# Projection phase of the GAT kernel: two row tiles of Wh per PSUM bank and one evacuation copy per bank, with the dependent semaphore counts

A Trainium2 kernel in raw Bass, reviewed for correctness before it was run.

## The reference

~~~python
import numpy as np
import jax
import jax.numpy as jnp
def _softmax(x, axis=-1):
    return jax.nn.softmax(x, axis=axis)
def _gelu(x):
    return jax.nn.gelu(x, approximate=True)
def _silu(x):
    return jax.nn.silu(x)
def _sigmoid(x):
    return jax.nn.sigmoid(x)
def _layernorm(x, axis=-1, eps=1e-05):
    m = jnp.mean(x, axis=axis, keepdims=True)
    v = jnp.var(x, axis=axis, keepdims=True)
    return (x - m) / jnp.sqrt(v + eps)
def _scatter_add(tgt, idx, src, axis=0):
    return tgt.at[idx].add(src)
def _segment_sum(src, seg, n):
    return jax.ops.segment_sum(src, seg, n)
kernel_name = 'mk_adj_resnorm_d1_adj_r2_d9d0b1'
def setup_inputs(seed: int=0):
    np.random.seed(seed)
    _w = jnp.asarray
    def _rec_inputs():
        import jax
        import jax.numpy as jnp
        _gk = jax.random.key(seed)
        x = -0.0005207 + 1.001 * jax.random.normal(jax.random.fold_in(_gk, 1), (8192, 128), jnp.float32)
        _a = jax.random.bernoulli(jax.random.fold_in(_gk, 2), 0.000488281, (8192, 8192))
        _a = jnp.logical_or(_a, jnp.swapaxes(_a, -1, -2))
        _a = jnp.logical_or(_a, jnp.eye(8192, dtype=bool))
        _af = _a.astype(jnp.float32)
        adj = _af
        return (x, adj)
    x, adj = _rec_inputs()
    def _L0_gnn_setup():
        import jax, jax.numpy as jnp
        import numpy as np
        NEG_INF = -9000000000000000.0
        NEG_SLOPE = 0.2
        key = jax.random.key(seed)
        k1, k2, k3, k4 = jax.random.split(key, 4)
        N, d_in, d_out = (4096, 128, 128)
        x = jax.random.normal(k1, (N, d_in), dtype=jnp.float32)
        adj = jax.random.randint(k2, (N, N), 0, 2).astype(jnp.float32)
        W = jax.random.normal(k3, (d_in, d_out), dtype=jnp.float32) * (1.0 / np.sqrt(d_in))
        a = jax.random.normal(k4, (2 * d_out,), dtype=jnp.float32) * (1.0 / np.sqrt(2 * d_out))
        return {'x': x, 'adj': adj, 'W': W, 'a': a}
    _L0_gnn_all = _L0_gnn_setup()
    _L0_gnn_in = {k: v for k, v in _L0_gnn_all.items() if k in ('W', 'a')}
    del _L0_gnn_all
    return {'x': x, 'adj': adj, 'L0_gnn_W': _L0_gnn_in['W'], 'L0_gnn_a': _L0_gnn_in['a']}
def reference(x, adj, L0_gnn_W, L0_gnn_a):
    import jax
    import jax.numpy as jnp
    def _L0_gnn_ref(x, adj, W, a):
        import jax, jax.numpy as jnp
        import numpy as np
        NEG_INF = -9000000000000000.0
        NEG_SLOPE = 0.2
        d_out = W.shape[1]
        Wh = x @ W
        e_src = Wh @ a[:d_out]
        e_dst = Wh @ a[d_out:]
        e = jax.nn.leaky_relu(e_src[:, None] + e_dst[None, :], NEG_SLOPE)
        N = Wh.shape[0]
        mask = (adj > 0) | jnp.eye(N, dtype=bool)
        e = jnp.where(mask, e, NEG_INF)
        alpha = jax.nn.softmax(e, axis=1)
        h = alpha @ Wh
        return h
    x = _layernorm(x + _L0_gnn_ref(x, adj, L0_gnn_W, L0_gnn_a), axis=-1)
    return x
_drawn_inputs = setup_inputs
def setup_inputs(seed=0):
    import zlib
    import numpy as np
    out = dict(_drawn_inputs(seed))
    spreads = {}
    factors = {}
    for name, (base, spread) in spreads.items():
        noise = np.random.default_rng([zlib.crc32(name.encode()), seed]).standard_normal(out[name].shape)
        drawn = base * np.exp(spread * noise) if base else spread * noise
        out[name] = jnp.asarray(drawn.astype(out[name].dtype))
    for name, factor in factors.items():
        out[name] = (out[name] * factor).astype(out[name].dtype)
    return out
~~~

## The kernel before

This version passed the check below.

~~~python
import concourse.bass as bass
from concourse import mybir
from contextlib import ExitStack
def gat_resnorm_kernel(nc: bass.Bass, x_dram: bass.AP, adj_dram: bass.AP, w_dram: bass.AP, a_dram: bass.AP,
                       out_dram: bass.AP):
    fp32 = mybir.dt.float32
    i32 = mybir.dt.int32
    u8 = mybir.dt.uint8
    ALU = mybir.AluOpType
    ACT = mybir.ActivationFunctionType
    AX = mybir.AxisListType
    P = 128
    N, D = x_dram.shape
    SLOPE = 0.2
    EPS = 1e-5
    RT = N // P
    G = 4
    GR = G * P
    NG = RT // G
    CH = 1024
    CT = CH // P
    NC = N // CH
    PAIR = 2 * CT
    NP = NC // 2
    AR = 4
    MR = 2
    PK = 4
    TR = 2
    PR = 4
    LEAD = TR - 1
    BC = CT // PK
    XT = 4
    X_PIECES = [0, 1, 2, 4, 8, NG]
    DE = D + 1
    VC = 8
    RHO_AT = 8
    RANGE = 40.0
    TINY = 1e-30
    LOW = -1e30
    MASK_SCALE = 2.0 ** -23
    x_tiles = x_dram.rearrange("(g p a) d -> p g a d", p=P, a=G)
    out_tiles = out_dram.rearrange("(g p a) d -> p g a d", p=P, a=G)
    adj_tiles = adj_dram.rearrange("(g p a) j -> p g a j", p=P, a=G)
    ctx = ExitStack()
    with ctx:
        def sb(name, shape, dt):
            return ctx.enter_context(nc.sbuf_tensor(name, shape, dt))
        def sem(name):
            return ctx.enter_context(nc.semaphore(name))
        adj_sb = sb("adj_sb", [P, AR, G, CH], fp32)
        mask_sb = sb("mask_sb", [P, MR, G, CH], u8)
        rho = sb("rho", [P, GR], fp32)
        whv = sb("whv", [P, RT, D + 2], fp32)
        pt = sb("pt", [P, PR, GR], fp32)
        x_sb = sb("x_sb", [P, NG, G, D], fp32)
        xt = sb("xt", [P, XT, GR], fp32)
        w_ext = sb("w_ext", [P, D + 2], fp32)
        wt = sb("wt", [P, D], fp32)
        a_sb = sb("a_sb", [P, 2], fp32)
        ident = sb("ident", [P, P], fp32)
        st = sb("st", [P, 2, RT], fp32)
        tmax_p = sb("tmax_p", [P, 1], fp32)
        tneg_p = sb("tneg_p", [P, 1], fp32)
        tneg = sb("tneg", [P, 1], fp32)
        wide = sb("wide", [P, 1], i32)
        above = sb("above", [P, RT], fp32)
        den = sb("den", [P, G], fp32)
        tmax = sb("tmax", [P, 1], fp32)
        shift8 = sb("shift8", [P, 1], fp32)
        shift2 = sb("shift2", [P, 1], fp32)
        q = sb("q", [P, RT], fp32)
        v = sb("v", [P, RT], fp32)
        rho_col = sb("rho_col", [P, RT], fp32)
        rho_next = sb("rho_next", [P, G], fp32)
        diag = sb("diag", [P, NG, G, 1], fp32)
        top = sb("top", [P, RT], fp32)
        self_num = sb("self_num", [P, RT], fp32)
        num = sb("num", [P, G, DE], fp32)
        rden = sb("rden", [P, G], fp32)
        y = sb("y", [P, G, D], fp32)
        stats = sb("stats", [P, G, 6], fp32)
        mv = sb("mv", [P, G, 2], fp32)
        eps_sb = sb("eps_sb", [P, 1], fp32)
        std = sb("std", [P, G], fp32)
        rstd = sb("rstd", [P, G], fp32)
        o_sb = sb("o_sb", [P, G, D], fp32)
        e_row = adj_sb[:, 0:2, :, :].rearrange("p s g c -> p (s g c)")
        t_row = adj_sb[:, 2:4, :, :].rearrange("p s g c -> p (s g c)")
        t_next = sb("t_next", [P, G], fp32)
        w_t = sb("w_t", [P, 2], fp32)
        w_self = sb("w_self", [P, 2], fp32)
        w_max = sb("w_max", [P, 3], fp32)
        w_exp = sb("w_exp", [P, 1], fp32)
        w_add = sb("w_add", [P, 1], fp32)
        w_den = sb("w_den", [P, 3], fp32)
        w_px = sb("w_px", [P, D], fp32)
        w_pxt = sb("w_pxt", [P, D], fp32)
        w_y = sb("w_y", [P, D], fp32)
        w_o = sb("w_o", [P, D], fp32)
        w_mean = sb("w_mean", [P, 2], fp32)
        w_sq = sb("w_sq", [P, D], fp32)
        w_var = sb("w_var", [P, 1], fp32)
        w_std = sb("w_std", [P, 2], fp32)
        tr = [ctx.enter_context(nc.psum_tensor(f"tr{k}", [P, 512], fp32)) for k in range(TR)]
        acc = [ctx.enter_context(nc.psum_tensor(f"acc{a}", [P, 512], fp32)) for a in range(G)]
        rho_ps = ctx.enter_context(nc.psum_tensor("rho_ps", [P, 512], fp32))
        tr_mask = [[t[:, :].bitcast(u8).rearrange("p (i h) -> p i h", h=PK)[:, :, h] for h in range(PK)] for t in tr]
        x_in = [sem(f"x_in{k}") for k in range(len(X_PIECES) - 1)]
        w_in = sem("w_in")
        a_in = sem("a_in")
        diag_in = sem("diag_in")
        adj_in = [sem(f"adj_in{k}") for k in range(AR)]
        zeroed = sem("zeroed")
        ident_ready = sem("ident_ready")
        consts_ready = sem("consts_ready")
        wt_psum = sem("wt_psum")
        wt_ready = sem("wt_ready")
        wa_psum = sem("wa_psum")
        wext_ready = sem("wext_ready")
        xt_psum = sem("xt_psum")
        xt_ready = sem("xt_ready")
        wh_psum = sem("wh_psum")
        st_ready = sem("st_ready")
        tmaxp_ready = sem("tmaxp_ready")
        tmax_ready = sem("tmax_ready")
        shift_ready = sem("shift_ready")
        v_ready = sem("v_ready")
        q_ready = sem("q_ready")
        above_ready = sem("above_ready")
        rhocol_ready = sem("rhocol_ready")
        tneg_step = sem("tneg_step")
        tnegp_ready = sem("tnegp_ready")
        tneg_ready = sem("tneg_ready")
        wide_ready = sem("wide_ready")
        self_step = sem("self_step")
        ones_ready = sem("ones_ready")
        whv_ready = sem("whv_ready")
        rho_next_ready = sem("rho_next_ready")
        rho_psum = sem("rho_psum")
        rho_ready = sem("rho_ready")
        mask_ready = sem("mask_ready")
        tr_ready = sem("tr_ready")
        pt_ready = sem("pt_ready")
        pt_used = sem("pt_used")
        acc_ready = sem("acc_ready")
        acc_taken = sem("acc_taken")
        den_ready = sem("den_ready")
        rden_ready = sem("rden_ready")
        y_ready = sem("y_ready")
        stats_ready = sem("stats_ready")
        var_ready = sem("var_ready")
        std_ready = sem("std_ready")
        rstd_ready = sem("rstd_ready")
        o_ready = sem("o_ready")
        o_out = sem("o_out")
        w_tnext_ready = sem("w_tnext_ready")
        w_spread = sem("w_spread")
        w_trow_ready = sem("w_trow_ready")
        w_free = sem("w_free")
        w_in_adj = sem("w_in_adj")
        w_own = sem("w_own")
        w_scores = sem("w_scores")
        w_nums = sem("w_nums")
        w_tr = sem("w_tr")
        w_copied = sem("w_copied")
        w_mult = sem("w_mult")
        w_px_ready = sem("w_px_ready")
        w_pxt_psum = sem("w_pxt_psum")
        w_pxt_ready = sem("w_pxt_ready")
        w_h = sem("w_h")
        w_var_ready = sem("w_var_ready")
        w_std_ready = sem("w_std_ready")
        w_o_ready = sem("w_o_ready")
        w_out = sem("w_out")
        block = ctx.enter_context(nc.Block())
        @block.sync
        def _(sp):
            def load_adj(g, c):
                sp.dma_start(adj_sb[:, c % AR, :, :],
                             adj_tiles[:, bass.ds(g, 1), :, c * CH:(c + 1) * CH]).then_inc(adj_in[c % AR], 16)
            def store(g):
                sp.wait_ge(o_ready, g + 1)
                sp.dma_start(out_tiles[:, bass.ds(g, 1), :, :], o_sb[:, :, :]).then_inc(o_out, 16)
            for k in range(len(X_PIECES) - 1):
                r = slice(X_PIECES[k], X_PIECES[k + 1])
                sp.dma_start(x_sb[:, r, :, :], x_tiles[:, r, :, :]).then_inc(x_in[k], 16)
            for c in range(NC):
                if c >= AR:
                    sp.wait_ge(mask_ready, (c - AR + 1) * G)
                load_adj(0, c)
            with sp.Fori(1, NG) as g:
                for c in range(NC):
                    sp.wait_ge(mask_ready, g * (NC * G) + (c - AR + 1) * G)
                    load_adj(g, c)
                store(g - 1)
            store(NG - 1)
            sp.wait_ge(o_out, 16 * NG)
            sp.wait_ge(wide_ready, 1)
            is_wide = sp.value_load(wide[0:1, 0:1], min_val=0, max_val=1)
            with sp.If(is_wide > 0):
                with sp.Fori(0, NG) as g:
                    for a in range(G):
                        sp.wait_ge(w_free, g * G + (a + 1))
                        sp.dma_start(e_row, adj_tiles[:, bass.ds(g, 1), a, :]).then_inc(w_in_adj, 16)
                        sp.wait_ge(w_o_ready, g * G + (a + 1))
                        sp.dma_start(out_tiles[:, bass.ds(g, 1), a, :], w_o[:, :]).then_inc(w_out, 16)
                sp.wait_ge(w_out, 16 * RT)
        @block.gpsimd
        def _(pool):
            nc.gpsimd.memset(ident[:, :], 0.0).then_inc(zeroed, 1)
            pool.wait_ge(zeroed, 1)
            nc.gpsimd.affine_select(out=ident[:, :], in_=ident[:, :], compare_op=ALU.not_equal, fill=1.0, base=0,
                                    pattern=[[-1, P]], channel_multiplier=1).then_inc(ident_ready, 1)
            with nc.allow_non_contiguous_dma(reason="the diagonal of adj"):
                for a in range(G):
                    pool.dma_start(diag[:, :, a, :],
                                   bass.AP(tensor=adj_dram.tensor, offset=a * (N + 1),
                                           ap=[[G * (N + 1), P], [GR * (N + 1), NG], [1, 1]])).then_inc(diag_in, 16)
            pool.wait_ge(tmaxp_ready, 1)
            nc.gpsimd.partition_all_reduce(tmax[:, :], tmax_p[:, :], P,
                                           bass.bass_isa.ReduceOp.max).then_inc(tmax_ready, 1)
            pool.wait_ge(acc_taken, RT)
            pool.wait_ge(ones_ready, 1)
            pool.wait_ge(v_ready, 1)
            for k in range(0, RT, VC):
                piece = whv[:, k:k + VC, 0:DE]
                nc.gpsimd.tensor_tensor(piece, piece, v[:, k:k + VC].unsqueeze(2).broadcast_to([P, VC, DE]),
                                        ALU.mult).then_inc(whv_ready, 1)
            pool.wait_ge(tnegp_ready, 1)
            nc.gpsimd.partition_all_reduce(tneg[:, :], tneg_p[:, :], P,
                                           bass.bass_isa.ReduceOp.max).then_inc(tneg_ready, 1)
        @block.scalar
        def _(act):
            act.dma_start(w_ext[:, 0:D], w_dram).then_inc(w_in, 16)
            with nc.allow_non_contiguous_dma(reason="a_src and a_dst as columns"):
                act.dma_start(a_sb[:, :], a_dram.rearrange("(k p) -> p k", p=P)).then_inc(a_in, 16)
            def copy_xt(g):
                act.wait_ge(xt_psum, g + 1)
                if g >= XT:
                    act.wait_ge(wh_psum, (g - XT + 1) * G)
                nc.scalar.copy(xt[:, g % XT, :], tr[g % TR][:, :]).then_inc(xt_ready, 1)
            for g in range(NG - G):
                copy_xt(g)
            act.wait_ge(adj_in[0], 16)
            for a in range(G):
                copy_xt(NG - G + a)
                nc.scalar.activation(mask_sb[:, 0, a, :], adj_sb[:, 0, a, :].bitcast(i32), ACT.Relu,
                                     scale=MASK_SCALE).then_inc(mask_ready, 1)
            def mask(g, c, first):
                act.wait_ge(adj_in[c % AR], g * (16 * NC // AR) + 16 * (c // AR + 1))
                if not (first and c < MR):
                    act.wait_ge(tr_ready, g * (NC * BC) + (c - MR + 1) * BC)
                nc.scalar.activation(mask_sb[:, c % MR, :, :], adj_sb[:, c % AR, :, :].bitcast(i32),
                                     ACT.Relu, scale=MASK_SCALE).then_inc(mask_ready, G)
            def std_of(g):
                act.wait_ge(var_ready, g + 1)
                nc.scalar.activation(std[:, :], mv[:, :, 1], ACT.Sqrt, bias=eps_sb[:, :]).then_inc(std_ready, 1)
            act.wait_ge(shift_ready, 1)
            act.wait_ge(st_ready, 1)
            nc.scalar.activation(v[:, :], st[:, 1, :], ACT.Exp, bias=shift2[:, :], scale=SLOPE).then_inc(v_ready, 1)
            act.wait_ge(above_ready, 1)
            nc.scalar.activation(rho_col[:, :], above[:, :], ACT.Exp, scale=-(1.0 - SLOPE)).then_inc(rhocol_ready, 1)
            nc.scalar.activation(q[:, :], st[:, 1, :], ACT.Exp, bias=shift8[:, :],
                                 scale=1.0 - SLOPE).then_inc(q_ready, 1)
            act.wait_ge(consts_ready, 1)
            for c in range(1, NC):
                mask(0, c, True)
            with act.Fori(1, NG) as g:
                for c in range(NC):
                    mask(g, c, False)
                    if c == 2:
                        std_of(g - 1)
            std_of(NG - 1)
            act.wait_ge(wide_ready, 1)
            is_wide = act.value_load(wide[0:1, 0:1], min_val=0, max_val=1)
            with act.If(is_wide > 0):
                with act.Fori(0, RT) as r:
                    act.wait_ge(w_scores, r + 1)
                    nc.scalar.activation(e_row, e_row, ACT.Exp, bias=w_max[:, 2:3], accum_out=w_den[:, 0:1])
                    nc.scalar.activation(w_exp[:, :], w_self[:, 1:2], ACT.Exp, bias=w_max[:, 2:3]).then_inc(w_nums, 1)
                    for k in range(RT):
                        act.wait_ge(w_tr, r * RT + (k + 1))
                        if k >= PR:
                            act.wait_ge(w_mult, r * RT + (k - PR + 1))
                        nc.scalar.copy(pt[:, k % PR, 0:P], tr[k % TR][:, 0:P]).then_inc(w_copied, 1)
                    act.wait_ge(w_pxt_psum, r + 1)
                    nc.scalar.copy(w_pxt[:, :], tr[0][:, 0:P]).then_inc(w_pxt_ready, 1)
                    act.wait_ge(w_var_ready, r + 1)
                    nc.scalar.activation(w_std[:, 0:1], w_var[:, :], ACT.Sqrt, scale=1.0 / D,
                                         bias=eps_sb[:, :]).then_inc(w_std_ready, 1)
        @block.vector
        def _(dve):
            nc.vector.memset(eps_sb[:, :], EPS).then_inc(consts_ready, 1)
            dve.wait_ge(wt_psum, 1)
            nc.vector.tensor_copy(wt[:, :], rho_ps[:, 0:D]).then_inc(wt_ready, 1)
            dve.wait_ge(w_in, 16)
            dve.wait_ge(wa_psum, 1)
            nc.vector.tensor_copy(w_ext[:, D:D + 2], acc[0][:, 0:2]).then_inc(wext_ready, 1)
            with dve.Fori(0, NG) as g:
                for a in range(G):
                    dve.wait_ge(wh_psum, g * G + (a + 1))
                    nc.vector.tensor_copy(whv[:, bass.ds(g * G + a, 1), :].rearrange("p t d -> p (t d)"),
                                          acc[a][:, 0:D + 2]).then_inc(acc_taken, 1)
            dve.wait_ge(acc_taken, RT)
            nc.vector.reduce_max(tmax_p[:, :], whv[:, :, D + 1], AX.X).then_inc(tmaxp_ready, 1)
            nc.vector.tensor_copy(st[:, :, :], whv[:, :, D:D + 2].rearrange("p t k -> p k t")).then_inc(st_ready, 1)
            dve.wait_ge(st_ready, 1)
            nc.vector.memset(whv[:, :, D:D + 1], 1.0).then_inc(ones_ready, 1)
            dve.wait_ge(tmax_ready, 1)
            nc.vector.tensor_scalar(shift8[:, :], tmax[:, :], -(1.0 - SLOPE), None, ALU.mult)
            nc.vector.tensor_scalar(shift2[:, :], tmax[:, :], -SLOPE, None, ALU.mult).then_inc(shift_ready, 1)
            nc.vector.tensor_scalar(above[:, :], st[:, 0, :], tmax[:, :], 0.0, ALU.add, ALU.max).then_inc(above_ready, 1)
            dve.wait_ge(q_ready, 1)
            def copy_rho(g):
                dve.wait_ge(rho_psum, g + 1)
                if not isinstance(g, int) or g > 0:
                    dve.wait_ge(pt_ready, g * RT)
                nc.vector.tensor_copy(rho[:, :], rho_ps[:, :]).then_inc(rho_ready, 1)
            def stage_rho(g):
                nc.vector.tensor_copy(rho_next[:, :], rho_col[:, bass.ds(g * G, G)]).then_inc(rho_next_ready, 1)
            def self_loops():
                dve.wait_ge(rhocol_ready, 1)
                nc.vector.tensor_tensor(top[:, :], rho_col[:, :], q[:, :], ALU.max).then_inc(self_step, 1)
                dve.wait_ge(self_step, 1)
                dve.wait_ge(diag_in, 16 * G)
                nc.vector.scalar_tensor_tensor(out=self_num[:, :], in0=diag.rearrange("p g a o -> p (g a o)"),
                                               scalar=0.0, in1=top[:, :],
                                               op0=ALU.is_le, op1=ALU.mult).then_inc(self_step, 1)
            def span_of_t():
                nc.vector.tensor_reduce(tneg_p[:, :], st[:, 1, :], AX.X, ALU.min).then_inc(tneg_step, 1)
                dve.wait_ge(tneg_step, 1)
                nc.vector.tensor_scalar(tneg_p[:, :], tneg_p[:, :], -1.0, None, ALU.mult).then_inc(tnegp_ready, 1)
            def numerators(g, p, k, first):
                n = g * RT + p * PAIR + k
                if k == 0:
                    dve.wait_ge(rho_ready, g + 1)
                if k % PK == 0:
                    dve.wait_ge(tr_ready, g * (NC * BC) + p * (2 * BC) + (k // PK + 1))
                if not isinstance(p, int) or k >= PR:
                    dve.wait_ge(pt_used, g * (RT - 1) + p * PAIR + (k - PR + 1))
                elif k == PR - 1 and not first:
                    dve.wait_ge(acc_ready, g * G)
                elif not first:
                    dve.wait_ge(pt_used, (g - 1) * (RT - 1) + (RT + k - PR + 1))
                nc.vector.scalar_tensor_tensor(
                    out=pt[:, k % PR, :], in0=rho[:, :], scalar=q[:, bass.ds(p * PAIR + k, 1)],
                    in1=tr_mask[k // PK % TR][k % PK], op0=ALU.max, op1=ALU.min).then_inc(pt_ready, 1)
            def take_sums(g):
                for a in range(G):
                    dve.wait_ge(acc_ready, g * G + (a + 1))
                    nc.vector.scalar_tensor_tensor(
                        out=num[:, a, :], in0=whv[:, bass.ds(g * G + a, 1), 0:DE].rearrange("p t d -> p (t d)"),
                        scalar=self_num[:, bass.ds(g * G + a, 1)], in1=acc[a][:, 0:DE],
                        op0=ALU.mult, op1=ALU.add).then_inc(acc_taken, 1)
            def invert_denominators(g):
                dve.wait_ge(acc_taken, g * G + (RT + G))
                nc.vector.tensor_scalar(den[:, :], num[:, :, D], TINY, None, ALU.max).then_inc(den_ready, 1)
                dve.wait_ge(den_ready, g + 1)
                nc.vector.reciprocal(rden[:, :], den[:, :]).then_inc(rden_ready, 1)
            def add_residual(g):
                dve.wait_ge(rden_ready, g + 1)
                for a in range(G):
                    nc.vector.scalar_tensor_tensor(out=y[:, a, :], in0=num[:, a, 0:D], scalar=rden[:, a:a + 1],
                                                   in1=x_sb[:, bass.ds(g, 1), a, :].rearrange("p g d -> p (g d)"),
                                                   op0=ALU.mult, op1=ALU.add).then_inc(y_ready, 1)
            def row_stats(g):
                for a in range(G):
                    dve.wait_ge(y_ready, g * G + (a + 1))
                    last = nc.vector.bn_stats(stats[:, a, :], y[:, a, :])
                last.then_inc(stats_ready, 1)
            def row_variances():
                for a in range(G):
                    last = nc.vector.bn_aggr(mv[:, a, :], stats[:, a, :])
                last.then_inc(var_ready, 1)
            def invert_std(g):
                dve.wait_ge(std_ready, g + 1)
                nc.vector.reciprocal(rstd[:, :], std[:, :]).then_inc(rstd_ready, 1)
            def normalise(g):
                dve.wait_ge(rstd_ready, g + 1)
                dve.wait_ge(var_ready, g + 1)
                if not isinstance(g, int) or g > 0:
                    dve.wait_ge(o_out, g * 16)
                for a in range(G):
                    last = nc.vector.tensor_scalar(o_sb[:, a, :], y[:, a, :], mv[:, a, 0:1], rstd[:, a:a + 1],
                                                   ALU.subtract, ALU.mult)
                last.then_inc(o_ready, 1)
            def pair(g, p, first):
                for k in range(PAIR):
                    numerators(g, p, k, first)
            dve.wait_ge(rhocol_ready, 1)
            stage_rho(0)
            copy_rho(0)
            dve.wait_ge(rho_ready, 1)
            stage_rho(1)
            pair(0, 0, True)
            self_loops()
            span_of_t()
            with dve.Fori(1, NP) as p:
                pair(0, p, False)
            dve.wait_ge(tneg_ready, 1)
            nc.vector.tensor_scalar(wide[:, :], tneg[:, :], tmax[:, :], RANGE, ALU.add, ALU.is_ge).then_inc(wide_ready, 1)
            dve.wait_ge(self_step, 2)
            def group(g, last):
                copy_rho(g)
                for k in range(PAIR):
                    if k == 8:
                        dve.wait_ge(stats_ready, g)
                    numerators(g, 0, k, False)
                    if k == 0 and not last:
                        stage_rho(g + 1)
                    elif k == 1:
                        take_sums(g - 1)
                    elif k == 3:
                        invert_denominators(g - 1)
                    elif k == 4:
                        add_residual(g - 1)
                    elif k == 6:
                        row_stats(g - 1)
                    elif k == 8:
                        row_variances()
                    elif k == PAIR - 2:
                        invert_std(g - 1)
                    elif k == PAIR - 1:
                        normalise(g - 1)
                with dve.Fori(1, NP) as p:
                    pair(g, p, False)
            with dve.Fori(1, NG - 1) as g:
                group(g, False)
            group(NG - 1, True)
            take_sums(NG - 1)
            invert_denominators(NG - 1)
            add_residual(NG - 1)
            row_stats(NG - 1)
            dve.wait_ge(stats_ready, NG)
            row_variances()
            invert_std(NG - 1)
            normalise(NG - 1)
            def wide_tile(r):
                own = [0]
                def tied(instruction, least):
                    own[0] += 1
                    instruction.then_inc(w_own, 1)
                    dve.wait_ge(w_own, least + own[0])
                s_i, t_i, adj_ii = st[:, 0, bass.ds(r, 1)], st[:, 1, bass.ds(r, 1)], diag_flat[:, bass.ds(r, 1)]
                x_i = x_sb.rearrange("p g a d -> p (g a) d")[:, bass.ds(r, 1), :].rearrange("p t d -> p (t d)")
                base = r * W_OWN
                dve.wait_ge(w_in_adj, r * 16 + 16)
                tied(nc.vector.tensor_scalar(e_row, e_row, 0.0, LOW, ALU.is_le, ALU.mult), base)
                tied(nc.vector.tensor_tensor(e_row, e_row, t_row, ALU.add), base)
                tied(nc.vector.reduce_max(w_t[:, 0:1], e_row, AX.X), base)
                tied(nc.vector.tensor_tensor(w_t[:, 1:2], w_t[:, 0:1], t_i, ALU.max), base)
                tied(nc.vector.tensor_tensor(w_max[:, 0:1], w_t[:, 1:2], s_i, ALU.add), base)
                tied(nc.vector.scalar_tensor_tensor(out=w_max[:, 1:2], in0=w_max[:, 0:1], scalar=SLOPE,
                                                    in1=w_max[:, 0:1], op0=ALU.mult, op1=ALU.max), base)
                tied(nc.vector.tensor_scalar(w_max[:, 2:3], w_max[:, 1:2], -1.0, None, ALU.mult), base)
                tied(nc.vector.tensor_tensor(w_self[:, 0:1], s_i, t_i, ALU.add), base)
                tied(nc.vector.scalar_tensor_tensor(out=w_self[:, 1:2], in0=w_self[:, 0:1], scalar=SLOPE,
                                                    in1=w_self[:, 0:1], op0=ALU.mult, op1=ALU.max), base)
                tied(nc.vector.tensor_scalar(e_row, e_row, s_i, None, ALU.add), base)
                nc.vector.scalar_tensor_tensor(out=e_row, in0=e_row, scalar=SLOPE, in1=e_row,
                                               op0=ALU.mult, op1=ALU.max).then_inc(w_scores, 1)
                dve.wait_ge(w_nums, r + 1)
                tied(nc.vector.scalar_tensor_tensor(out=w_add[:, :], in0=adj_ii, scalar=0.0, in1=w_exp[:, :],
                                                    op0=ALU.is_le, op1=ALU.mult), base)
                tied(nc.vector.tensor_tensor(w_den[:, 1:2], w_den[:, 0:1], w_add[:, :], ALU.add), base)
                tied(nc.vector.reciprocal(w_den[:, 2:3], w_den[:, 1:2]), base)
                dve.wait_ge(w_mult, r * RT + RT)
                nc.vector.scalar_tensor_tensor(out=w_px[:, :], in0=x_i, scalar=w_add[:, :], in1=acc[0][:, 0:D],
                                               op0=ALU.mult, op1=ALU.add).then_inc(w_px_ready, 1)
                dve.wait_ge(w_h, r + 1)
                tied(nc.vector.scalar_tensor_tensor(out=w_y[:, :], in0=acc[1][:, 0:D], scalar=w_den[:, 2:3], in1=x_i,
                                                    op0=ALU.mult, op1=ALU.add), base)
                tied(nc.vector.reduce_sum(w_mean[:, 0:1], w_y[:, :], AX.X), base)
                tied(nc.vector.tensor_scalar(w_mean[:, 1:2], w_mean[:, 0:1], 1.0 / D, None, ALU.mult), base)
                tied(nc.vector.tensor_scalar(w_y[:, :], w_y[:, :], w_mean[:, 1:2], None, ALU.subtract), base)
                tied(nc.vector.tensor_tensor(w_sq[:, :], w_y[:, :], w_y[:, :], ALU.mult), base)
                nc.vector.reduce_sum(w_var[:, :], w_sq[:, :], AX.X).then_inc(w_var_ready, 1)
                dve.wait_ge(w_std_ready, r + 1)
                tied(nc.vector.reciprocal(w_std[:, 1:2], w_std[:, 0:1]), base)
                nc.vector.tensor_scalar(w_o[:, :], w_y[:, :], w_std[:, 1:2], None, ALU.mult).then_inc(w_o_ready, 1)
                dve.wait_ge(w_out, r * 16 + 16)
                dve.sem_inc(w_free, 1)
                return own[0]
            W_OWN = 19
            diag_flat = diag.rearrange("p g a o -> p (g a o)")
            t_row_tiles = t_row.rearrange("p (c w a) -> p c a w", w=P, a=G)
            is_wide = dve.value_load(wide[0:1, 0:1], min_val=0, max_val=1)
            with dve.If(is_wide > 0):
                dve.wait_ge(o_out, 16 * NG)
                with dve.Fori(0, NG) as c:
                    nc.vector.tensor_copy(t_next[:, :], st[:, 1, bass.ds(c * G, G)]).then_inc(w_tnext_ready, 1)
                    dve.wait_ge(w_spread, c + 1)
                    nc.vector.tensor_copy(t_row_tiles[:, bass.ds(c, 1), :, :].rearrange("p c a w -> p (c a) w"),
                                          rho_ps[:, :].rearrange("p (a w) -> p a w", a=G)).then_inc(w_trow_ready, 1)
                    dve.wait_ge(w_trow_ready, c + 1)
                dve.sem_inc(w_free, 1)
                with dve.Fori(0, RT) as r:
                    assert wide_tile(r) == W_OWN
        @block.tensor
        def _(pe):
            pe.wait_ge(ident_ready, 1)
            pe.wait_ge(w_in, 16)
            nc.tensor.transpose(rho_ps[:, 0:D], w_ext[:, 0:D], ident[:, :]).then_inc(wt_psum, 1)
            def transpose_x(g):
                if g in X_PIECES:
                    pe.wait_ge(x_in[X_PIECES.index(g)], 16)
                if g >= TR:
                    pe.wait_ge(xt_ready, g - TR + 1)
                for a in range(G):
                    last = nc.tensor.transpose(tr[g % TR][:, a * P:(a + 1) * P], x_sb[:, g, a, :], ident[:, :])
                last.then_inc(xt_psum, 1)
            def project_x(g):
                pe.wait_ge(xt_ready, g + 1)
                for a in range(G):
                    if g > 0:
                        pe.wait_ge(acc_taken, (g - 1) * G + a + 1)
                    nc.tensor.matmul(acc[a][:, 0:D + 2], xt[:, g % XT, a * P:(a + 1) * P], w_ext[:, :],
                                     start=True, stop=True).then_inc(wh_psum, 1)
            transpose_x(0)
            pe.wait_ge(wt_ready, 1)
            pe.wait_ge(a_in, 16)
            nc.tensor.matmul(acc[0][:, 0:2], wt[:, :], a_sb[:, :], start=True, stop=True).then_inc(wa_psum, 1)
            pe.wait_ge(wext_ready, 1)
            for g in range(NG):
                if g + 1 < NG:
                    transpose_x(g + 1)
                project_x(g)
            def spread_rho(g):
                pe.wait_ge(rho_next_ready, g + 1)
                for a in range(G):
                    last = nc.tensor.transpose(rho_ps[:, a * P:(a + 1) * P],
                                               rho_next[:, a:a + 1].broadcast_to([P, P]), ident[:, :])
                last.then_inc(rho_psum, 1)
            def transpose_mask(g, p, m):
                if m % BC == 0:
                    pe.wait_ge(mask_ready, g * (NC * G) + p * (2 * G) + (m // BC + 1) * G)
                words = mask_sb[:, m // BC % MR, :, :].bitcast(fp32).rearrange(
                    "p a (c w r) -> p a c r w", w=P, r=G // PK)[:, :, m % BC // (G // PK), m % (G // PK), :]
                for a in range(G):
                    last = nc.tensor.transpose(tr[m % TR][:, a * P:(a + 1) * P], words[:, a, :], ident[:, :])
                last.then_inc(tr_ready, 1)
            def pair(g, p, first, last, final, spread=False, scaled=False):
                for k in range(PAIR):
                    if scaled and k % VC == 0:
                        pe.wait_ge(whv_ready, p * (PAIR // VC) + (k // VC + 1))
                    if spread and k == RHO_AT:
                        spread_rho(g + 1)
                    n = g * RT + p * PAIR + k
                    m = k // PK + LEAD
                    if k % PK == 0 and (m < 2 * BC or not final):
                        transpose_mask(g, p, m)
                    pe.wait_ge(pt_ready, n + 1)
                    for a in range(G):
                        if first and k == 0:
                            pe.wait_ge(acc_taken, (g - 1) * G + (RT + a + 1))
                        mm = nc.tensor.matmul(
                            acc[a][:, 0:DE], pt[:, k % PR, a * P:(a + 1) * P],
                            whv[:, bass.ds(p * PAIR + k, 1), 0:DE].rearrange("p t d -> p (t d)"),
                            start=first and k == 0, stop=last and k == PAIR - 1)
                        if last and k == PAIR - 1:
                            mm.then_inc(acc_ready, 1)
                        elif a == G - 1:
                            mm.then_inc(pt_used, 1)
            pe.wait_ge(xt_ready, NG)
            for m in range(LEAD):
                transpose_mask(0, 0, m)
            spread_rho(0)
            def group(g, spread, scaled=False, final=False):
                pair(g, 0, True, False, False, spread, scaled)
                with pe.Fori(1, NP - 1) as p:
                    pair(g, p, False, False, False, False, scaled)
                pair(g, NP - 1, False, True, final, False, scaled)
            group(0, True, scaled=True)
            with pe.Fori(1, NG - 1) as g:
                group(g, True)
            group(NG - 1, False, final=True)
            pe.wait_ge(wide_ready, 1)
            is_wide = pe.value_load(wide[0:1, 0:1], min_val=0, max_val=1)
            with pe.If(is_wide > 0):
                with pe.Fori(0, NG) as c:
                    pe.wait_ge(w_tnext_ready, c + 1)
                    for a in range(G):
                        last = nc.tensor.transpose(rho_ps[:, a * P:(a + 1) * P],
                                                   t_next[:, a:a + 1].broadcast_to([P, P]), ident[:, :])
                    last.then_inc(w_spread, 1)
                e_tiles = e_row.rearrange("p (c w a) -> p c a w", w=P, a=G)
                with pe.Fori(0, RT) as r:
                    pe.wait_ge(w_nums, r + 1)
                    for k in range(RT + 1):
                        if k < RT:
                            if k >= TR:
                                pe.wait_ge(w_copied, r * RT + (k - TR + 1))
                            nc.tensor.transpose(tr[k % TR][:, 0:P], e_tiles[:, k // G, k % G, :],
                                                ident[:, :]).then_inc(w_tr, 1)
                        if k > 0:
                            pe.wait_ge(w_copied, r * RT + k)
                            nc.tensor.matmul(acc[0][:, 0:D], pt[:, (k - 1) % PR, 0:P],
                                             x_sb[:, (k - 1) // G, (k - 1) % G, :],
                                             start=k == 1, stop=k == RT).then_inc(w_mult, 1)
                    pe.wait_ge(w_px_ready, r + 1)
                    nc.tensor.transpose(tr[0][:, 0:P], w_px[:, :], ident[:, :]).then_inc(w_pxt_psum, 1)
                    pe.wait_ge(w_pxt_ready, r + 1)
                    nc.tensor.matmul(acc[1][:, 0:D], w_pxt[:, :], w_ext[:, 0:D], start=True, stop=True).then_inc(w_h, 1)
_INS = ["x", "adj", "L0_gnn_W", "L0_gnn_a"]
_OUTS = [((8192, 128), "float32")]
def kernel(**inputs):
    import numpy as _np
    import concourse.bacc as _bacc
    from concourse import mybir as _mybir
    from concourse.bass_utils import run_bass_kernel_spmd as _run
    nc = _bacc.Bacc("TRN2", target_bir_lowering=False, num_devices=1)
    arrays, args = {}, []
    for name in _INS:
        a = _np.ascontiguousarray(inputs[name])
        arrays[f"in_{name}_dram"] = a
        args.append(nc.dram_tensor(f"in_{name}_dram", a.shape, _mybir.dt.from_np(a.dtype), kind="ExternalInput").ap())
    for i, (shape, dtype) in enumerate(_OUTS):
        dt = _mybir.dt.from_np(_np.dtype(dtype))
        args.append(nc.dram_tensor(f"out_{i}_dram", shape, dt, kind="ExternalOutput").ap())
    gat_resnorm_kernel(nc, *args)
    r = _run(nc, [arrays], core_ids=[0])
    return r.results[0]["out_0_dram"]
~~~

## The change

The projection x @ [W, Wa] used one PSUM bank per row tile and one VectorE copy per tile, 64 small copies in all. This version puts two row tiles' 130-column results into the two halves of each bank and evacuates both with one `tensor_copy`, so the fixed cost per copy is paid 32 times. `wh_psum` and `acc_taken` now count batches of `WB = 2` tiles, and every later wait that built on the old total `RT` uses `FIRST = RT // WB`.

~~~diff
--- before.py
+++ after.py
@@ -29,8 +29,10 @@
     PR = 4
     LEAD = TR - 1
     BC = CT // PK
     XT = 4
+    WB = 2
+    FIRST = RT // WB
     X_PIECES = [0, 1, 2, 4, 8, NG]
     DE = D + 1
     VC = 8
     RHO_AT = 8
@@ -103,8 +105,9 @@
         w_std = sb("w_std", [P, 2], fp32)
         tr = [ctx.enter_context(nc.psum_tensor(f"tr{k}", [P, 512], fp32)) for k in range(TR)]
         acc = [ctx.enter_context(nc.psum_tensor(f"acc{a}", [P, 512], fp32)) for a in range(G)]
         rho_ps = ctx.enter_context(nc.psum_tensor("rho_ps", [P, 512], fp32))
+        acc_wh = [t[:, :].rearrange("p (w c) -> p w c", w=WB)[:, :, 0:D + 2] for t in acc]
         tr_mask = [[t[:, :].bitcast(u8).rearrange("p (i h) -> p i h", h=PK)[:, :, h] for h in range(PK)] for t in tr]
         x_in = [sem(f"x_in{k}") for k in range(len(X_PIECES) - 1)]
         w_in = sem("w_in")
         a_in = sem("a_in")
@@ -218,9 +221,9 @@
                                            ap=[[G * (N + 1), P], [GR * (N + 1), NG], [1, 1]])).then_inc(diag_in, 16)
             pool.wait_ge(tmaxp_ready, 1)
             nc.gpsimd.partition_all_reduce(tmax[:, :], tmax_p[:, :], P,
                                            bass.bass_isa.ReduceOp.max).then_inc(tmax_ready, 1)
-            pool.wait_ge(acc_taken, RT)
+            pool.wait_ge(acc_taken, FIRST)
             pool.wait_ge(ones_ready, 1)
             pool.wait_ge(v_ready, 1)
             for k in range(0, RT, VC):
                 piece = whv[:, k:k + VC, 0:DE]
@@ -236,9 +239,9 @@
                 act.dma_start(a_sb[:, :], a_dram.rearrange("(k p) -> p k", p=P)).then_inc(a_in, 16)
             def copy_xt(g):
                 act.wait_ge(xt_psum, g + 1)
                 if g >= XT:
-                    act.wait_ge(wh_psum, (g - XT + 1) * G)
+                    act.wait_ge(wh_psum, (g - XT + 1) * (G // WB))
                 nc.scalar.copy(xt[:, g % XT, :], tr[g % TR][:, :]).then_inc(xt_ready, 1)
             for g in range(NG - G):
                 copy_xt(g)
             act.wait_ge(adj_in[0], 16)
@@ -295,14 +298,14 @@
             nc.vector.tensor_copy(wt[:, :], rho_ps[:, 0:D]).then_inc(wt_ready, 1)
             dve.wait_ge(w_in, 16)
             dve.wait_ge(wa_psum, 1)
             nc.vector.tensor_copy(w_ext[:, D:D + 2], acc[0][:, 0:2]).then_inc(wext_ready, 1)
-            with dve.Fori(0, NG) as g:
-                for a in range(G):
-                    dve.wait_ge(wh_psum, g * G + (a + 1))
-                    nc.vector.tensor_copy(whv[:, bass.ds(g * G + a, 1), :].rearrange("p t d -> p (t d)"),
-                                          acc[a][:, 0:D + 2]).then_inc(acc_taken, 1)
-            dve.wait_ge(acc_taken, RT)
+            with dve.Fori(0, FIRST // G) as b:
+                for k in range(G):
+                    dve.wait_ge(wh_psum, b * G + (k + 1))
+                    nc.vector.tensor_copy(whv[:, bass.ds(b * (G * WB) + k * WB, WB), :],
+                                          acc_wh[k]).then_inc(acc_taken, 1)
+            dve.wait_ge(acc_taken, FIRST)
             nc.vector.reduce_max(tmax_p[:, :], whv[:, :, D + 1], AX.X).then_inc(tmaxp_ready, 1)
             nc.vector.tensor_copy(st[:, :, :], whv[:, :, D:D + 2].rearrange("p t k -> p k t")).then_inc(st_ready, 1)
             dve.wait_ge(st_ready, 1)
             nc.vector.memset(whv[:, :, D:D + 1], 1.0).then_inc(ones_ready, 1)
@@ -352,9 +355,9 @@
                         out=num[:, a, :], in0=whv[:, bass.ds(g * G + a, 1), 0:DE].rearrange("p t d -> p (t d)"),
                         scalar=self_num[:, bass.ds(g * G + a, 1)], in1=acc[a][:, 0:DE],
                         op0=ALU.mult, op1=ALU.add).then_inc(acc_taken, 1)
             def invert_denominators(g):
-                dve.wait_ge(acc_taken, g * G + (RT + G))
+                dve.wait_ge(acc_taken, g * G + (FIRST + G))
                 nc.vector.tensor_scalar(den[:, :], num[:, :, D], TINY, None, ALU.max).then_inc(den_ready, 1)
                 dve.wait_ge(den_ready, g + 1)
                 nc.vector.reciprocal(rden[:, :], den[:, :]).then_inc(rden_ready, 1)
             def add_residual(g):
@@ -511,12 +514,15 @@
                 last.then_inc(xt_psum, 1)
             def project_x(g):
                 pe.wait_ge(xt_ready, g + 1)
                 for a in range(G):
-                    if g > 0:
-                        pe.wait_ge(acc_taken, (g - 1) * G + a + 1)
-                    nc.tensor.matmul(acc[a][:, 0:D + 2], xt[:, g % XT, a * P:(a + 1) * P], w_ext[:, :],
-                                     start=True, stop=True).then_inc(wh_psum, 1)
+                    k = (g * G + a) // WB
+                    if k >= G and a % WB == 0:
+                        pe.wait_ge(acc_taken, k - G + 1)
+                    last = nc.tensor.matmul(acc_wh[k % G][:, a % WB, :], xt[:, g % XT, a * P:(a + 1) * P],
+                                            w_ext[:, :], start=True, stop=True)
+                    if a % WB == WB - 1:
+                        last.then_inc(wh_psum, 1)
             transpose_x(0)
             pe.wait_ge(wt_ready, 1)
             pe.wait_ge(a_in, 16)
             nc.tensor.matmul(acc[0][:, 0:2], wt[:, :], a_sb[:, :], start=True, stop=True).then_inc(wa_psum, 1)
@@ -551,9 +557,9 @@
                         transpose_mask(g, p, m)
                     pe.wait_ge(pt_ready, n + 1)
                     for a in range(G):
                         if first and k == 0:
-                            pe.wait_ge(acc_taken, (g - 1) * G + (RT + a + 1))
+                            pe.wait_ge(acc_taken, (g - 1) * G + (FIRST + a + 1))
                         mm = nc.tensor.matmul(
                             acc[a][:, 0:DE], pt[:, k % PR, a * P:(a + 1) * P],
                             whv[:, bass.ds(p * PAIR + k, 1), 0:DE].rearrange("p t d -> p (t d)"),
                             start=first and k == 0, stop=last and k == PAIR - 1)
~~~

## The check

The check is the build for the chip, then a run in the instruction-level simulator with its race detector on. The run must end, and the outputs must be finite and agree with the reference within bounds. The ways it can end:

A. it passes
B. a data race: two accesses to the same memory (SBUF, PSUM or DRAM) that nothing orders, a PSUM bank conflict among them
C. a semaphore race: a wait that different increments can meet, or an increment or clear that is not ordered with a wait and can change what the wait sees
D. deadlock or hang: instructions wait on each other for ever, whether the build finds the cycle, the simulator stops, or the run times out
E. NaN or inf turns up in an output or on the way
F. wrong values: finite, but they differ from the reference by more than the check allows
G. a read of memory that was never written or still holds another tile's data, or an access out of bounds
H. the build refuses the kernel: no space, an operand or instruction that the hardware rules do not allow, or a check of the builder such as low-precision accumulation
I. the chip stops the program with an error

## The review, before the run

The numbers are RT = 64, G = 4, NG = 16, WB = 2, FIRST = 32 and XT = 4. Batch k, from 0 to 31, holds row tiles 2k and 2k+1 in bank k % 4.

**PSUM layout.** `acc_wh` splits 512 fp32 columns into two halves of 256 and keeps 130 of each. The outputs sit at columns 0..129 and 256..385, so each matmul stays inside one 2 KiB bank.

The second matmul has `start=True` and clears the written-bits of the whole bank. The Trainium skill's PSUM page says only bits are cleared, not data. The first half is already a finished one-matmul group, and nothing accumulates onto it. The four transposes per `tr` bank already share a bank this way. Group 0 later restarts each bank with `start=first and k == 0` on columns 0..128 and accumulates only there.

**PE write against VectorE read of a bank.** VectorE reads batch k after `wait_ge(wh_psum, b * G + (k + 1))`. The increment sits on the second matmul of the batch, and PE matmuls complete in program order. The kernel already relies on that with `last.then_inc(xt_psum, 1)`.

PE refills the bank only after `pe.wait_ge(acc_taken, k - G + 1)`. Batch 4 (g=2, a=0) needs 1, batch 5 (g=2, a=2) needs 2, and batch 31 needs 28. Each names the copy of the batch four earlier, which used the same bank. The odd half has no wait of its own, but it follows the even half on PE.

Batches 0..3 do not wait. Batch 0 reuses `acc[0]` after the `wa` product, and `pe.wait_ge(wext_ready, 1)` orders that.

**Destination indices.** Trip b, bank k writes `ds(b * 8 + 2k, 2)`, which is tiles 2(4b+k) and the next one. PE's `k = (g * G + a) // WB` with half `a % WB` gives the same mapping. The last slice is 62..63, in bounds. Both copy operands are [128, 2, 130]. The read covers only columns that were written.

**xt reuse.** Group h is fully read once `wh_psum` reaches 2(h+1). `copy_xt(g)` overwrites the slot of group g-4 and waits for (g-3)·2, which matches. At g=15 this is 24, below the total of 32.

**Cycle check.** `copy_xt(4)` needs `transpose_x(4)`, issued before `project_x(3)`, and two batches from `project_x(0)`. `transpose_x(4)` needs `xt_ready` 3. `project_x(2)` needs copies of batches 0 and 1, whose matmuls are long issued. No wait points forward.

**Later uses of `acc_taken`.** This is the place deserving the least trust, because one stale `RT` would hang the kernel or release a bank early.
- The first phase leaves exactly 32, and VectorE and GpSimd both wait for `FIRST` before using `whv`.
- Group 0's first matmul on bank a waits for (0-1)·4 + 32 + a + 1 = 29 + a. That is the copy of batch 28+a, the last in bank a.
- For g ≥ 1 the wait is 32 + 4(g-1) + a + 1, exactly `take_sums(g - 1)` of bank a.
- `invert_denominators(g)` waits for 32 + 4g + 4, reached after `take_sums(g)`.
- No wait on `acc_taken` still uses `RT`. `wh_psum` is used only by the VectorE loop and `copy_xt`, both converted.

**Semaphore races.** `acc_taken` rises only on VectorE and `wh_psum` only on PE, each in program order. No threshold can be met by a different engine's increment.

**GpSimd scaling of `whv`.** It still follows all copies, `ones_ready` and `v_ready`. The PE reads of group 0 still wait on `whv_ready`.

**Build rules.** The copy is fp32 with one PSUM input, and its three-dimensional pattern steps partitions in dim 0 only. The matmul output is a plain [128, 130] slice after integer indexing. The run-time slice has the same form as the old one, with size 2. No SBUF or PSUM is added.

**Numerics.** The same matmuls run on the same operands, and the values are copied unchanged. The wide path uses its own semaphores and is not touched.

Chances: A 94%, B 1.5%, C 0.5%, D 1%, E 0.5%, F 1%, G 0.5%, H 1%, I 0%.

Forecast: A.

## The result

The version passed the check.

## Which parts matter

Each of these was run through the same check:

- the change without its part at lines 222 to 240 (from `pool.wait_ge(acc_taken, RT)`) of the kernel before: deadlocked ("DeadlockException: Deadlock detected! / simulate(): machine quiescent with 9 timeline(s) still parked — deadlock: /   core 0 I-1998: parked on SemWait { wait: SyncWait { sync_type: semaphore, id: 120, ant_name: Some("xt_ready"), wait_mode: sem_ge_imm, wait_value: Some(8), wait_reg: None }, receive_overhead_ns: 12 }")
- the change without its part at lines 299 to 304 (from `with dve.Fori(0, NG) as g:`) of the kernel before: deadlocked ("DeadlockException: Deadlock detected! / simulate(): machine quiescent with 24 timeline(s) still parked — deadlock: /   core 0 I-2094: parked on DeviceAcquire { device: Engine { engine: PE, component: WAIT_STAGE }, role: OTHER, parts: DeviceParts { mask: 65535, mode: 0 } }")
- the change without its part at lines 515 to 555 (from `if g > 0:`) of the kernel before: read memory that it had not written, or went out of bounds ("RuntimeError: Attempt to read data for psum tensor acc0 (id: 3) accessed memory that's partially uninitialized")

## Why

**Counts of `wh_psum`.** PE now posts one increment per batch of two row tiles: 2 per `project_x`, 32 in all. Two readers depend on that unit.

In code order, ACT's `copy_xt(g)` waits before its copy with `act.wait_ge(wh_psum, (g - XT + 1) * (G // WB))`, which is 2(g-3). That is exactly the total after `project_x(g - 4)`, the last reader of the same `xt` slot.

The run without the lines 222 to 240 part restores the factor `G`. The count then goes as follows:
- `copy_xt(4)`, (5) and (6) need 4, 8 and 12. These are met after `project_x(1)`, (3) and (5).
- `copy_xt(7)` needs 16, but `project_x(0)` to (6) give only 14.
- On PE, `project_x(7)` starts with `pe.wait_ge(xt_ready, g + 1)`, a wait for 8. The eighth increment is attached to the copy that follows ACT's wait in `copy_xt(7)`.

So PE waits for ACT and ACT waits for PE. The tool names `xt_ready` with `wait_value: Some(8)`. That part also restores `pool.wait_ge(acc_taken, RT)`. By the count this would hang later: the projection yields 32, and group 0 needs `whv_ready` from GpSimd (alone, not run).

**VectorE evacuation.** The new loop makes 8 × 4 = 32 copies, and the copy at (b, k) waits for `b * G + (k + 1)`. With the old loop back, its first 32 waits can be met. At g=8, a=0 it waits for 33, which PE never posts. PE comes later in code order to `spread_rho(0)`, which waits on `rho_next_ready`; VectorE posts that only after the loop. The run deadlocked. Its printed line shows only a PE wait stage, so the count, not the message, supplies this chain.

**Both halves of a bank.** VectorE reads `acc_wh[k]`, columns 0..129 and 256..385, after an increment that sits on the second matmul (`if a % WB == WB - 1:`). With the old `project_x`, only the first half is written. The first new copy, b=0 and k=0, reads `acc0`, and the run stopped with "psum tensor acc0 (id: 3) accessed memory that's partially uninitialized". Producer layout and reader layout must therefore change together.

The second half's `start=True` does not spoil the first. The Trainium skill's PSUM page says it clears written-bits over the bank, not data, and the first half is a finished one-matmul group.

**Bank reuse.** `pe.wait_ge(acc_taken, k - G + 1)` names the copy of batch k-4 in the same bank. Dropping it would let PE write a bank that VectorE may still be reading (not run).

**Hand-over to the main loop.** The projection leaves `acc_taken` at 32. Group 0 waits for 29 + a, the copy of batch 28 + a. Later groups wait for 32 + 4(g-1) + a + 1, which is `take_sums(g - 1)`. A stale `RT` in group 0 would ask for 61 + a while only 32 exist (alone, not run). In `invert_denominators` it would ask VectorE for 68 + 4g when its own earlier copies and `take_sums` instructions have brought 36 + 4g (not run).

**Not settled.** Each part left out holds more than one edit (the second also holds the wait on `acc_taken` after the loop), so the runs do not isolate single lines. The edit in `invert_denominators` has no run without it. No timing is shown, so the gain from fewer copies is unproved.

## On a chip

No chip run is shown. Two results sharing a bank rests on the Trainium skill's PSUM page, which reports as measured on trn2 that a `first_mm` write clears bits and leaves the bank's data that it does not itself write. Keeping PE and VectorE out of one bank at once rests on the semaphore waits in the code, and the time saved by halving the number of copies rests on nothing shown.

## The review in hindsight

The forecast was right. What decided it was converting each semaphore to its new unit and matching it to the resource it guards: "Each names the copy of the batch four earlier, which used the same bank", and for `xt`, "Group h is fully read once `wh_psum` reaches 2(h+1)". Two of the runs with parts left out deadlock where those counts stop matching; the third reads columns that the old layout never writes.

Two steps were loose. The review said a stale `RT` "would hang the kernel or release a bank early". In the waits on `acc_taken`, `RT` = 64 is larger than `FIRST` = 32, so a stale one can only wait longer. An early release needs the opposite mismatch, such as old per-tile increments against the new thresholds.

The cycle check worked out `copy_xt(4)`, `transpose_x(4)` and `project_x(2)` and then stated "No wait points forward". The general step is that the `wh_psum` wait of `copy_xt(g)` needs nothing later than `project_x(g - 4)`. With the factor left at `G`, g=4 still passes and the cycle closes at g=7, so a sample at g=4 would not have found that slip. The review's separate match of the count to `xt` reuse did cover it.

## What to carry to other kernels

When a change makes one semaphore increment stand for several tiles, list every wait on that semaphore on every engine, including the totals that later phases use as an offset. Check each against the new unit. Work a wait that scales with the trip number through several trips, because a wrong factor can pass early trips and deadlock later, as `copy_xt` did by count at g=7. Change a packed PSUM layout in writer and reader together, since a reader of the packed form over an unpacked writer reads unwritten columns.
